# A change to a kernel

A Trainium2 kernel in raw Bass. Each change is traced through the code before it is run; then its result is given, and at the end why.

## The inputs

From the reference program:

~~~python
kernel_name = 'mk_prb_d2_jaxref_r8_d1cbe7'
~~~

The reference program's inputs, by name, type and shape:

~~~text
L0_attn_tokens: float32 [8, 512, 128]
L0_attn_wq: float32 [8, 128, 64]
L0_attn_wk: float32 [8, 128, 64]
L0_attn_wv: float32 [8, 128, 64]
L0_attn_wo: float32 [8, 64, 128]
L0_attn_w_lr: float32 [128, 2]
L0_attn_w_target: float32 [128, 128]
L0_attn_w_gates: float32 [128, 8]
L0_attn_rms_w: float32 [128]
L0_ffn_gate_w: float32 [16, 128]
L0_ffn_gate_bias: float32 [16]
L0_ffn_w1: float32 [16, 64, 128]
L0_ffn_w2: float32 [16, 128, 64]
L0_ffn_w3: float32 [16, 64, 128]
L0_ffn_ws1: float32 [64, 128]
L0_ffn_ws2: float32 [128, 64]
L0_ffn_ws3: float32 [64, 128]
L1_attn_Wq: float32 [128, 128]
L1_attn_Wk: float32 [128, 128]
L1_attn_Wv: float32 [128, 128]
L1_attn_Wo: float32 [128, 128]
L1_ffn_Wqkv: float32 [6, 128, 3072]
L1_ffn_q_scale: float32 [6, 64]
L1_ffn_k_scale: float32 [6, 64]
L1_ffn_Wo: float32 [6, 1024, 128]
L1_ffn_ln_g: float32 [6, 128]
L1_ffn_ln_b: float32 [6, 128]
L1_ffn_W1: float32 [6, 128, 682]
L1_ffn_b1: float32 [6, 682]
L1_ffn_W2: float32 [6, 341, 128]
L1_ffn_b2: float32 [6, 128]
~~~

## The kernel

This version passes the check below. Parts that the changes do not touch are left out, as marked.

~~~python
from contextlib import ExitStack
import numpy as np
import concourse.bass as bass
from concourse import mybir
F32 = mybir.dt.float32
BF16 = mybir.dt.bfloat16
ALU = mybir.AluOpType
ACT = mybir.ActivationFunctionType
AX = mybir.AxisListType
P = 128
D = 128
B, N = 8, 512
T = N // P
NEG = -1.0e30
BANKS, BANK = 8, 512
H0, E0 = 8, 64
# ... lines 17 to 19 left out
H1, E1 = 16, 8
HG = 4
DEPTH, HL, EL, WIN = 6, 16, 64, 32
INNER = HL * EL
PAIRSL = INNER // P
DI = int(D * 4 * 2 / 3)
CW = [114, 114, 113]
# ... lines 27 to 30 left out
class Steps:
    def __init__(self, sem, keys, past=()):
        self.sem, self.keys, self.past = sem, list(keys), set(past)
        self.at = {k: n + 1 for n, k in enumerate(self.keys)}
# ... lines 35 to 37 left out
    def prime(self, eng, but=0):
        if self.n > but:
            eng.sem_inc(self.sem, self.n - but)
        self.sent = self.n - but
    def value(self, it, key):
        return (it + 1) * self.n + self.at[key]
    def before(self, it, key):
        return it * self.n + self.at[key]
    def wait(self, eng, it, key):
        if key not in self.past:
            eng.wait_ge(self.sem, self.value(it, key))
    def wait_before(self, eng, it, key):
        if key not in self.past:
            eng.wait_ge(self.sem, self.before(it, key))
    def done(self, ins, key):
        assert self.keys[self.sent % self.n] == key, (key, self.keys[self.sent % self.n])
        self.sent += 1
        ins.then_inc(self.sem, 1)
def settle(eng, passed):
    eng.sem_inc(passed, 1)
class Ring:
    def __init__(self, filled, slots, banks=BANKS):
        self.steps = Steps(filled, [key for key, _ in slots])
        self.banks = banks
        self.index = {key: n for n, (key, _) in enumerate(slots)}
        self.readers = [r for _, r in slots]
    def bank(self, key):
        return self.index[key] % self.banks
    def take(self, pe, it, key):
        n = self.index[key]
        if n >= self.banks:
            for steps, k in self.readers[n - self.banks]:
                steps.wait(pe, it, k)
        else:
            last = max(m for m in range(len(self.readers)) if m % self.banks == n % self.banks)
            for steps, k in self.readers[last]:
                steps.wait_before(pe, it, k)
        return self.bank(key)
# ... lines 76 to 79 left out
        last = max(m for m in range(len(self.readers)) if m % self.banks == n % self.banks)
        return [(steps, steps.at[k]) for steps, k in self.readers[last] if k not in steps.past]
    def take_both(self, pe, it, keys, also=()):
        latest = {}
        for steps, at in [*also, *(one for key in keys for one in self.freed(key))]:
            latest[steps] = max(at, latest.get(steps, at))
        for steps, at in latest.items():
            pe.wait_ge(steps.sem, it * steps.n + at)
        return [self.bank(key) for key in keys]
    def full(self, eng, it, key):
        self.steps.wait(eng, it, key)
        return self.bank(key)
class Chain:
    def __init__(self, eng, sem, n, once=False):
        self.eng, self.sem, self.n, self.sent, self.once = eng, sem, n, 0, once
# ... lines 95 to 101 left out
PARITIES = 2
WK = 2 * WIN
# ... lines 104 to 130 left out
class Shared:
    def __init__(self, nc, ctx):
        def sb(name, shape, dt=F32):
            return ctx.enter_context(nc.sbuf_tensor(name, shape, dt))
        self.ident = sb("ident", [P, P])
        self.identb = sb("identb", [P, P], BF16)
        self.maskc = sb("maskc", [P, P], BF16)
# ... lines 138 to 141 left out
        self.passed = ctx.enter_context(nc.semaphore("passed"))
        self.state = sb("state", [P, B + 1, N + 1])
        self.psum = [ctx.enter_context(nc.psum_tensor(f"psum{b}", [P, BANK], F32)) for b in range(BANKS)]
# ... lines 145 to 151 left out
def wide_heads(extra):
    out = []
    for n in range(UNITS0 + PV_LAG0):
# ... lines 155 to 158 left out
        if n >= PV_LAG0:
            m = n - PV_LAG0
            out.append(("ap", m))
            if m % T == T - 1:
                out.append(("oc", m // T))
        out += extra.get(n, [])
    return out
def narrow_heads(r, scores):
    s = scores + [[]] * (T - len(scores))
    out = s[0] + [("bt", r, 0)] + s[1] + [("bt", r, 1), ("bp", r, 0)] + s[2] + [("bt", r, 2), ("bp", r, 1)]
    return out + s[3] + [("bt", r, 3), ("bp", r, 2), ("bp", r, 3), ("oe", r)]
def scores_of(r):
    return [[("bs", r, i)] for i in reversed(range(T))]
def flat(parts):
    return [step for part in parts for step in part]
# ... lines 174 to 180 stand in the diff
MIXED = [("gs",), ("h1", 0), ("h3", 0), ("ag",), ("ct",), ("cb", 0), ("h1", 1), ("h3", 1), ("cb", 1), ("ab",)]
EXPERT = MIXED + expert_chunks(range(2, CH0 + 1)) + [("nx", 0), ("nx", 1), ("nx", 2), ("y",)]
FIRST = [("nx", 0), ("nx", 1), ("nx", 2)]
HEAD = [("xt",), ("tt",), ("gr",)] + projections() + wide_heads(SPLIT) + EXPERT
# ... lines 185 to 188 left out
NARROW_OUT = [("bo", 3), ("ot",), ("y1",)]
LAST = [("ln",)] + NARROW_IN + NARROW + narrow_heads(3, []) + [("bo", 2)] + NARROW_OUT
PROJECTED = projections()
LOOP = ([("xt",), ("tt",), ("gr",), ("ln",)] + PROJECTED[:7] + [("x1t",)] + PROJECTED[7:9] + [("q1",), ("k1",)]
        + PROJECTED[9:10] + [("v1",), ("bs", 0, 3)] + PROJECTED[10:11] + [("bs", 0, 2)] + PROJECTED[11:]
        + [("bs", 0, 1), ("bs", 0, 0), ("bn", 0)] + NARROW + narrow_heads(3, []) + [("bo", 2)]
        + wide_heads({**SPLIT, 1: [("bo", 3), ("rt", 0)], 3: [("ot",), ("rt", 2)], 5: [("y1",), ("rt", 4)]}) + EXPERT)
class Buffers0:
    def __init__(self, nc, ctx):
        def sb(name, shape, dt=F32):
            return ctx.enter_context(nc.sbuf_tensor(name, shape, dt))
        GR = H0 + EXPERTS
        self.maskc_f, self.maskw_f = sb("maskc_f", [P, P]), sb("maskw_f", [P, 2, WK])
        self.wq, self.wk, self.wv = (sb(n, [P, H0 * E0]) for n in ("wq", "wk", "wv"))
# ... lines 203 to 210 left out
        self.hmq, self.hmk, self.kone = sb("hmq", [P, RANKS]), sb("hmk", [P, RANKS]), sb("kone", [P, RANKS])
# ... lines 212 to 218 left out
        self.xnT, self.tT = sb("xnT", [P, N]), sb("tT", [P, N])
# ... lines 220 to 223 left out
        self.kept = sb("kept", [P, T, EXPERTS])
        self.rank16, self.comb = sb("rank16", [P, T, EXPERTS]), sb("comb", [P, T, EXPERTS])
        self.combT = sb("combT", [EXPERTS, N])
# ... lines 227 to 233 stand in the diff
        self.act1, self.hT = sb("act1", [P, 2, N]), sb("hT", [P, CH0 + 1, N])
        self.x1, self.x1n, self.x1T = sb("x1", [P, T, D]), sb("x1n", [P, T, D]), sb("x1T", [P, N])
        self.qz1, self.kz1 = sb("qz1", [P, RANKS, N]), sb("kz1", [P, RANKS, N])
        self.v1a = sb("v1a", [P, T, H1, 32])
        self.nm = sb("nm", [P, 2, T, P])
        self.pb = sb("pb", [P, 2, RANKS, N])
        self.oz, self.rec1, self.on = sb("oz", [P, 2, N]), sb("rec1", [P, RANKS, T, RANKS]), sb("on", [P, T, D])
        self.oT1, self.sumout = sb("oT1", [P, N]), sb("sumout", [P, T, D])
        self.const_loaded, self.const_made = (ctx.enter_context(nc.semaphore(n)) for n in ("const_loaded", "const_made"))
def pass0(nc, io, sh, ctx):
    buf = Buffers0(nc, ctx)
    for order, trips, first, name in ((FIRST, 1, 0, "n"), (HEAD, 1, 0, "h"), (LOOP, B - 1, 1, "m"), (LAST, 1, B, "l")):
        with ExitStack() as inner:
            mixed_layer(nc, io, sh, buf, inner, order, trips, first, name)
def mixed_layer(nc, io, sh, buf, ctx, order, trips, first, name):
    ident, identb, maskc, state, psum = sh.ident, sh.identb, sh.maskc, sh.state, sh.psum
# ... lines 250 to 258 left out
    qT, kT, v, negmax, prob, probT, sums, rsum = buf.qT, buf.kT, buf.v, buf.negmax, buf.prob, buf.probT, buf.sums, buf.rsum
    gain, gT, oT, act1, hT, x1, x1n, x1T = buf.gain, buf.gT, buf.oT, buf.act1, buf.hT, buf.x1, buf.x1n, buf.x1T
    qz1, kz1, v1a, nm, pb, oz, rec1, on = buf.qz1, buf.kz1, buf.v1a, buf.nm, buf.pb, buf.oz, buf.rec1, buf.on
# ... lines 262 to 267 stand in the diff
        return ctx.enter_context(nc.semaphore(what + "_" + name))
    EVERY = set(FIRST) | set(LOOP)
    def steps(what, step_of):
        found = lambda keys: [x for x in map(step_of, keys) if x is not None]
        keys = found(order)
        return Steps(sem(what) if keys else None, keys, set(found(EVERY)) - set(keys))
    def named(**kinds):
        return lambda key: kinds.get(key[0])
    def placed(*kinds):
        return lambda key: key if key[0] in kinds else None
    def each(kind, n):
        keys = [(key[1:], x) for key in order if key[0] == kind for x in range(n)]
        past = {(key[1:], x) for key in EVERY if key[0] == kind for x in range(n)} - set(keys)
        return keys, past
    def counted(what, kind, n):
        keys, past = each(kind, n)
        return Steps(sem(what) if keys else None, keys, past)
    x_loaded = sem("x_loaded") if ("nx", 0) in has else None
    xr_loaded = sem("xr_loaded") if ("y",) in has else None
    stored = sem("stored") if ("y1",) in has else None
    measured = steps("measured", lambda key: {("nx", 0): "var", ("nx", 1): "ms", ("ln",): "var1"}.get(key))
    normed = steps("normed", lambda key: {("nx", 1): "xn", ("nx", 2): "tn", ("ln",): "x1n"}.get(key))
# ... lines 290 to 293 left out
    turned_v = steps("turned_v", placed("at"))
    maxed_b = counted("maxed_b", "bs", RANKS)
# ... lines 296 to 300 left out
    rooted = steps("rooted", lambda key: {("nx", 0): "rstd", ("nx", 1): "rrms", ("ln",): "rstd1"}.get(key))
    copied = steps("copied", placed("xt", "gr", "q", "k", "v", "x1t", "v1", "ot", "ag", "ct"))
    qspread = steps("qspread", named(q1="q1"))
    exped = counted("exped", "as", 2)
    turned_s = steps("turned_s", placed("at"))
# ... lines 306 to 312 stand in the diff
    def slots_of(key):
        kind, at = key[0], key[1:]
        if kind == "as":
            return [((*key, e), [(exped, (at, e))]) for e in range(2)]
        if kind == "at":
            return [((*key, 0), [(turned_v, key)]), ((*key, 1), [(turned_s, key)])]
        if kind == "bs":
            return [((*key, g), [(maxed_b, (at, g))]) for g in range(RANKS)]
        if kind == "bt":
            return [((*key, g), [(exped_b, (at, g))]) for g in range(RANKS)]
        if kind == "ab":
            return [((*key, p), [(gained, (at, p))]) for p in range(PAIRS0)]
        freed = {"tt": (moved, "tT"), "y": (moved, "x1"), "y1": (moved, "sum"), "q1": (qspread, "q1"), "k1": (kspread, "k1"),
                 "bn": (augmented, key), "bo": (normed_b, key)}
        if kind in freed:
            return [(key, [freed[kind]])]
        if kind in ("xt", "gr", "q", "k", "v", "x1t", "v1", "ot", "ag", "ct"):
# ... lines 330 to 337 left out
    slots = [slot for key in order for slot in slots_of(key)]
    ring = Ring(sem("filled"), slots, BANKS - 1) if slots else None
    acc = psum[ACC]
    before_out = {("oe", r): ("oe", r - 1) for r in range(1, RANKS)}
    before_out.update({("oc", p): ("oc", p - 1) for p in range(1, PAIRS0)})
    before_out["oc", 0] = ("oe", RANKS - 1)
# ... lines 344 to 350 stand in the diff
             (kone, "kone"), (wq1, "wq1"), (wk1, "wk1"), (wv1, "wv1"), (wo1, "wo1")]
    ALL_LOADED = 16 * (len(loads) + 7)
    ALL_MADE = 11
    opening = order is FIRST
    tokens = "s (t p) d -> p (s t) d"
    def each_trip(eng, body):
        if trips == 1:
            body(0, first)
        else:
            with eng.Fori(0, trips) as it:
                body(it, it + first)
    with nc.Block() as block:
        @block.sync
        def _(sp):
            if opening:
                sp.dma_start(xin[:, :, :], io["x"][0:1].rearrange(tokens, p=P)).then_inc(x_loaded, 16)
                for dst, what in loads:
                    sp.dma_start(dst[tuple(slice(None) for _ in dst.shape)], io[what]).then_inc(const_loaded, 16)
# ... lines 369 to 378 left out
            def body(it, s):
                if ("y",) in has:
                    normed.wait_before(sp, it, "xn")
                    settle(sp, passed)
                    following = slice(1, 2) if trips == 1 else bass.ds((s + 1) % B, 1)
                    sp.dma_start(xin[:, :, :], io["x"][following].rearrange(tokens, p=P)).then_inc(x_loaded, 16)
                    moved.wait_before(sp, it, "x1")
                    settle(sp, passed)
                    own = slice(0, 1) if trips == 1 else bass.ds(s, 1)
                    sp.dma_start(xr[:, :, :], io["x"][own].rearrange(tokens, p=P)).then_inc(xr_loaded, 16)
                if ("y1",) in has:
                    moved.wait(sp, it, "sum")
                    settle(sp, passed)
                    done = slice(B - 1, B) if trips == 1 else bass.ds(s - 1, 1)
                    sp.dma_start(io["sums"][done].rearrange(tokens, p=P), sumout[:, :, :]).then_inc(stored, 16)
            each_trip(sp, body)
            if ("y1",) in has:
# ... lines 396 to 414 stand in the diff
                               (gain[:, :, :, :], 0.0), (state[:, :, :], 0.0)):
                nc.gpsimd.memset(dst, value).then_inc(const_made, 1)
            pool.wait_ge(const_made, 7)
            nc.gpsimd.memset(v1a[:, :, :, E1:E1 + 1], 1.0).then_inc(const_made, 1)
            pool.wait_ge(const_loaded, ALL_LOADED)
            nc.gpsimd.tensor_copy(identb[:, :], ident[:, :]).then_inc(const_made, 1)
            nc.gpsimd.tensor_copy(maskc[:, :], buf.maskc_f[:, :]).then_inc(const_made, 1)
            nc.gpsimd.tensor_copy(sh.maskw[:, :, :], buf.maskw_f[:, :, :]).then_inc(const_made, 1)
        @block.tensor
        def _(pe):
# ... lines 425 to 428 left out
            ring.steps.prime(pe)
            outs.prime(pe)
            def take(it, *keys, also=()):
                return [psum[b] for b in ring.take_both(pe, it, keys, also)]
            def turn4(it, key, src):
                ps, = take(it, key)
                for t in range(T):
                    last = nc.tensor.transpose(ps[:, t * P:(t + 1) * P], src(t), ident[:, :])
                ring.steps.done(last, key)
            def product(it, key, lhsT, rhs, m=P):
                ps, = take(it, key)
                ring.steps.done(nc.tensor.matmul(ps[0:m, :], lhsT, rhs, start=True, stop=True), key)
            def free_acc(it, out):
                if out in before_out:
                    evicted.wait(pe, it, before_out[out])
                else:
                    evicted.wait_before(pe, it, ("oc", PAIRS0 - 1))
            def fill(it, key):
# ... lines 447 to 455 left out
                elif kind == "gr":
                    pe.wait_ge(copied.sem, copied.value(it, ("xt",)))
                    pe.wait_ge(moved.sem, moved.value(it, "tT"))
                    settle(pe, passed)
                    ps, = take(it, key)
# ... lines 461 to 465 left out
                    ring.steps.done(last, key)
                elif kind in ("q", "k"):
                    w = wq if kind == "q" else wk
                    product(it, key, w[:, at[0] * P:(at[0] + 1) * P], tT[:, :])
                elif kind == "v":
# ... lines 471 to 477 stand in the diff
                    for e in range(2):
                        rows = slice(64 * e, 64 * e + 64)
                        nc.tensor.matmul(banks[e][:, 0:nk], qT[rows, p, i * P:(i + 1) * P], kT[rows, p, 0:nk],
                                         start=True, stop=False)
                    for e in range(2):
                        ring.steps.done(nc.tensor.matmul(banks[e][:, i * P:nk], identb[:, :], maskc[:, :],
                                                         start=False, stop=True), (*key, e))
                elif kind == "at":
                    p, i, nk = unit(at[0])
                    for e in range(2):
                        pe.wait_ge(exped.sem, exped.value(it, (at, e)))
                        settle(pe, passed)
                        ps, = take(it, (*key, e))
                        for j in range(i + 1):
                            last = nc.tensor.transpose(ps[:, j * P:(j + 1) * P],
                                                       prob[:, at[0] % PROBS0, e, j * P:(j + 1) * P], ident[:, :])
# ... lines 494 to 500 stand in the diff
                        pe.wait_ge(copied.sem, copied.value(it, ("v", T - 1)))
                        settle(pe, passed)
# ... lines 503 to 516 stand in the diff
                    settle(pe, passed)
                    turn4(it, key, lambda t: gain[:, t, :, :].rearrange("p b h -> p (b h)"))
                elif kind == "ab":
                    pe.wait_ge(copied.sem, copied.value(it, ("ag",)))
                    settle(pe, passed)
                    banks = take(it, *((*key, p) for p in range(PAIRS0)))
                    for p in range(PAIRS0):
                        rows = slice(32 * p, 32 * p + 32)
                        ring.steps.done(nc.tensor.matmul(banks[p][:, :], sel0[rows, :], gT[rows, :], start=True, stop=True),
                                        (*key, p))
                elif kind == "ct":
                    pe.wait_ge(routed.sem, routed.value(it, "comb"))
                    settle(pe, passed)
                    ps, = take(it, key)
                    for t in range(T):
                        last = nc.tensor.transpose(ps[0:EXPERTS, t * P:(t + 1) * P], comb[:, t, :], ident[:, :])
                    ring.steps.done(last, key)
# ... lines 534 to 536 left out
                elif kind == "cb":
                    if at[0] == 0:
                        pe.wait_ge(copied.sem, copied.value(it, ("ct",)))
                        settle(pe, passed)
                    product(it, key, sel[:, at[0], :], combT[:, :])
                elif kind == "y":
                    pe.wait_ge(gained.sem, gained.value(it, ((), PAIRS0 - 1)))
                    pe.wait_ge(gated.sem, gated.value(it, CH0))
                    settle(pe, passed)
                    ps, = take(it, key)
                    for t in range(T):
# ... lines 548 to 550 left out
                        for c in range(CH0 + 1):
                            m = chunk(c)
                            last = nc.tensor.matmul(yt, hT[0:m, c, t * P:(t + 1) * P], w2[0:m, c, :],
                                                    start=False, stop=(c == CH0))
                    ring.steps.done(last, key)
                elif kind == "x1t":
                    pe.wait_ge(normed.sem, normed.value(it, "x1n"))
                    settle(pe, passed)
                    turn4(it, key, lambda t: x1n[:, t, :])
                elif kind == "q1":
                    pe.wait_ge(copied.sem, copied.value(it, ("x1t",)))
# ... lines 562 to 565 left out
                elif kind == "v1":
                    ps, = take(it, key)
# ... lines 568 to 570 left out
                    ring.steps.done(last, key)
                elif kind == "bs":
                    r, i = at
                    nk = (i + 1) * P
                    if (r, i) == (0, T - 1):
                        pe.wait_ge(qspread.sem, qspread.value(it, "q1"))
                        pe.wait_ge(kspread.sem, kspread.value(it, "k1"))
                        settle(pe, passed)
                    banks = take(it, *((*key, g) for g in range(RANKS)))
                    for g in range(RANKS):
                        rows = slice(32 * g, 32 * g + 32)
                        nc.tensor.matmul(banks[g][:, 0:nk], qz1[rows, r, i * P:(i + 1) * P], kz1[rows, r, 0:nk],
                                         start=True, stop=False)
                    for g in range(RANKS):
                        ring.steps.done(nc.tensor.matmul(banks[g][:, i * P:nk], identb[:, :], maskc[:, :],
                                                         start=False, stop=True), (*key, g))
                elif kind == "bn":
                    r = at[0]
                    pe.wait_ge(maxed_b.sem, maxed_b.value(it, ((r, 0), RANKS - 1)))
                    settle(pe, passed)
                    turn4(it, key, lambda t: nm[:, r % 2, t, :])
                elif kind == "bt":
                    r, j = at
                    if j == 0:
                        pe.wait_ge(augmented.sem, augmented.value(it, ("bn", r)))
                        settle(pe, passed)
# ... lines 597 to 604 stand in the diff
                        free_acc(it, ("oe", r))
                        settle(pe, passed)
# ... lines 607 to 613 stand in the diff
                                                pb[:, j % 2, g, 0:N - j * P],
                                                start=(j == 0), stop=(j == T - 1), skip_group_check=True)
                    if j == T - 1:
                        outs.done(last, ("oe", r))
# ... lines 618 to 622 left out
                elif kind == "ot":
                    pe.wait_ge(normed_b.sem, normed_b.value(it, ("bo", RANKS - 1)))
                    settle(pe, passed)
                    turn4(it, key, lambda t: on[:, t, :])
                elif kind == "y1":
                    pe.wait_ge(copied.sem, copied.value(it, ("ot",)))
                    settle(pe, passed)
                    ps, = take(it, key)
# ... lines 631 to 633 left out
                    ring.steps.done(last, key)
            def body(it, s):
                for key in order:
                    fill(it, key)
            each_trip(pe, body)
        @block.scalar
        def _(act):
            for one in (rooted, copied, qspread, exped, turned_s, exped_b, evicted, silued):
                one.prime(act)
# ... lines 643 to 645 left out
            chain = Chain(act, rlink, sum(key in (("nx", 0), ("nx", 1), ("ln",)) for key in order))
            nc.scalar.preload_act_table_set(LN_EXP)
            def full(it, key):
                return psum[ring.full(act, it, key)]
            def rsqrt(it, key, out, tmp, src, scale, eps):
                chain.link(it, nc.scalar.activation(tmp, src, ACT.Ln, bias=eps[:, 0:1], scale=scale))
                rooted.done(nc.scalar.activation(out, tmp, ACT.Exp, scale=-0.5), key)
            def read(it, key):
# ... lines 654 to 663 left out
                elif kind == "xt":
                    copied.done(nc.scalar.copy(xnT[:, :], full(it, key)[:, :]), key)
                elif kind == "gr":
                    ps = full(it, key)
                    copied.done(nc.scalar.activation(egr[:, :, :], ps[:, 0:T * GR].rearrange("p (t c) -> p t c", t=T),
                                                     ACT.Exp, scale=-1.0), key)
                elif kind == "q":
                    copied.done(nc.scalar.activation(qT[:, at[0], :], full(it, key)[:, :], ACT.Copy,
                                                     scale=float(E0) ** -0.5), key)
                elif kind == "k":
                    copied.done(nc.scalar.copy(kT[:, at[0], :], full(it, key)[:, :]), key)
                elif kind == "v":
                    copied.done(nc.scalar.copy(v[:, at[0], :], full(it, key)[:, :]), key)
                elif kind == "as":
                    p, i, nk = unit(at[0])
                    for e in range(2):
                        maxed.wait(act, it, (at, e))
                        settle(act, passed)
                        exped.done(nc.scalar.activation(prob[:, at[0] % PROBS0, e, 0:nk], full(it, (*key, e))[:, 0:nk], ACT.Exp,
                                                        bias=negmax[:, at[0], e:e + 1],
# ... lines 684 to 690 stand in the diff
                elif kind == "ag":
                    copied.done(nc.scalar.copy(gT[:, :], full(it, key)[:, :]), key)
                elif kind == "ct":
                    copied.done(nc.scalar.copy(combT[:, :], full(it, key)[0:EXPERTS, :]), key)
                elif kind == "h1":
# ... lines 696 to 699 left out
                    silued.done(nc.scalar.activation(act1[0:m, c % 2, :], full(it, key)[0:m, :], ACT.Silu), c)
                    if c == CH0:
                        nc.scalar.preload_act_table_set(LN_EXP)
                elif kind == "x1t":
                    copied.done(nc.scalar.copy(x1T[:, :], full(it, key)[:, :]), key)
                elif kind == "q1":
                    ps = full(it, key)
                    for r in range(RANKS):
                        last = nc.scalar.activation(qz1[:, r, :], ps[:, :], ACT.Copy, scale=hmq[:, r:r + 1])
                    qspread.done(last, "q1")
                elif kind == "v1":
                    ps = full(it, key)[:, :].rearrange("p (t h e) -> p t h e", t=T, h=H1)
                    copied.done(nc.scalar.copy(v1a[:, :, :, 0:E1], ps), key)
                elif kind == "bt":
                    r, j = at
                    for g in range(RANKS):
                        exped_b.done(nc.scalar.activation(pb[:, j % 2, g, 0:N - j * P], full(it, (*key, g))[:, 0:N - j * P],
                                                          ACT.Exp), (at, g))
                elif kind == "oe":
                    outs.wait(act, it, key)
                    evicted.done(nc.scalar.copy(oz[:, at[0] % 2, :], acc[:, :]), key)
                elif kind == "ot":
                    copied.done(nc.scalar.copy(oT1[:, :], full(it, key)[:, :]), key)
            mv_of = lambda m: m[:, :, 1]
            def body(it, s):
                for key in order:
                    read(it, key)
                chain.end()
            each_trip(act, body)
        @block.vector
        def _(dve):
            for one in (measured, normed, moved, routed, kspread, maxed, turned_v, maxed_b, augmented, normed_b, multiplied,
                        gated, gained):
                one.prime(dve)
# ... lines 734 to 738 left out
            def full(it, key):
                return psum[ring.full(dve, it, key)]
            def moments(it, src, stats, mv, key):
                for t in range(T):
                    last = V.bn_stats(stats[:, t, :], src[:, t, :])
# ... lines 744 to 748 left out
            def normalize(it, dst, src, mv, scale, key, root, norm):
                measured.wait(dve, it, key)
                rooted.wait(dve, it, root)
                for t in range(T):
                    last = V.tensor_scalar(dst[:, t, :], src[:, t, :], mv[:, t, 0:1], scale[:, t:t + 1],
                                           ALU.subtract, ALU.mult)
                normed.done(last, norm)
            def rank(it, values, gt, eq, tie, out, n):
                other = values.unsqueeze(2).to_broadcast([P, T, n, n])
                own = values.unsqueeze(3).to_broadcast([P, T, n, n])
                V.tensor_tensor(gt, other, own, ALU.is_gt)
                yield
                chain.link(it, V.tensor_tensor(eq, other, own, ALU.is_equal))
                yield
                chain.link(it, V.tensor_tensor(eq, eq, tie[:, :, :].unsqueeze(1).to_broadcast([P, T, n, n]), ALU.mult))
# ... lines 764 to 766 left out
                chain.link(it, V.tensor_reduce(out[:, :, :], gt, AX.X, ALU.add))
            def route(it):
                score = sig[:, :, H0:GR]
                chain.link(it, V.tensor_tensor(biased[:, :, :], score,
                                               gbias[:, :].unsqueeze(1).to_broadcast([P, T, EXPERTS]), ALU.add))
# ... lines 772 to 779 left out
                wide = lambda a: a[:, :, :].rearrange("p t g -> p (t g)").unsqueeze(2).to_broadcast(groups)
# ... lines 781 to 788 left out
            def work(it, s, key):
# ... lines 790 to 793 left out
                elif key == ("nx", 1):
                    if ring is not None:
                        ring.steps.wait(dve, it, ("tt",))
# ... lines 797 to 810 left out
                elif kind == "tt":
                    moved.done(V.tensor_scalar(tT[:, :], full(it, key)[:, :], rmsw[:, 0:1], None, ALU.mult), "tT")
# ... lines 813 to 822 left out
                elif kind == "as":
                    p, i, nk = unit(at[0])
                    for e in range(2):
                        maxed.done(V.tensor_reduce(negmax[:, at[0], e:e + 1], full(it, (*key, e))[:, 0:nk],
# ... lines 827 to 833 stand in the diff
                    chain.link(it, V.reciprocal(rsum[:, :, :], sums[:, :, :]))
                    wide = [P, T, PAIRS0, H0]
                    moved.done(V.tensor_tensor(gain[:, :, :, 0:H0], rsum[:, :, :].unsqueeze(2).to_broadcast(wide),
                                               sig[:, :, 0:H0].unsqueeze(2).to_broadcast(wide), ALU.mult), "gain")
                elif kind == "ab":
                    for p in range(PAIRS0):
                        evicted.wait(dve, it, ("oc", p))
                        settle(dve, passed)
                        gained.done(V.tensor_tensor(oT[:, p, :], full(it, (*key, p))[:, :], oT[:, p, :], ALU.mult), (at, p))
                elif kind == "cb":
# ... lines 844 to 846 left out
                    ps = full(it, ("h3", c))
# ... lines 848 to 850 left out
                    gated.done(V.tensor_tensor(hT[:, c, :], full(it, key)[:, :], act1[:, c % 2, :], ALU.mult), c)
                elif key == ("h3", CH0):
# ... lines 853 to 855 left out
                    gated.done(V.tensor_tensor(hT[0:m, CH0, :], full(it, key)[0:m, :], act1[0:m, CH0 % 2, :], ALU.mult), CH0)
                elif kind == "y":
                    dve.wait_ge(xr_loaded, (it + 1) * 16)
                    settle(dve, passed)
                    moved.done(V.tensor_tensor(x1[:, :, :], full(it, key)[:, :].rearrange("p (t d) -> p t d", t=T),
# ... lines 861 to 866 left out
                elif kind == "k1":
                    ps = full(it, key)
                    for r in range(RANKS):
                        last = V.tensor_scalar(kz1[:, r, :], ps[:, :], hmk[:, r:r + 1], kone[:, r:r + 1], ALU.mult, ALU.add)
                    kspread.done(last, "k1")
                    copied.wait(dve, it, ("x1t",))
                    settle(dve, passed)
                    own = slice(B - 1, B) if trips == 1 else bass.ds(s - 1, 1)
                    V.tensor_copy(state[0:D // 2, own, 0:N].rearrange("p s n -> p (s n)"), x1T[0:D // 2, :])
                    V.tensor_copy(state[D // 2:D, own, 1:N + 1].rearrange("p s n -> p (s n)"), x1T[D // 2:D, :])
                elif kind == "bs":
                    r, i = at
                    for g in range(RANKS):
                        col = 32 * g + E1 * ((r + 1) % RANKS)
                        maxed_b.done(V.tensor_reduce(nm[:, r % 2, i, col:col + 1], full(it, (*key, g))[:, 0:(i + 1) * P],
                                                     AX.X, ALU.max, negate=True), (at, g))
                elif kind == "bn":
                    r = at[0]
                    augmented.done(V.tensor_tensor(qz1[:, r, :], full(it, key)[:, :], qz1[:, r, :], ALU.add), key)
                elif kind == "bo":
                    r = at[0]
                    src = full(it, key)[:, :].rearrange("p (t g c) -> p t g c", t=T, g=RANKS)
                    chain.link(it, V.reciprocal(rec1[:, r, :, :], src[:, :, :, E1]))
                    heads = on[:, :, :].rearrange("p t (g r e) -> p t g r e", g=RANKS, r=RANKS)
                    normed_b.done(V.tensor_tensor(heads[:, :, :, r, :], src[:, :, :, 0:E1],
                                                  rec1[:, r, :, :].unsqueeze(3).to_broadcast([P, T, RANKS, E1]), ALU.mult), key)
                elif kind == "y1":
                    ps = full(it, key)
# ... lines 895 to 899 left out
            def body(it, s):
                for key in order:
                    work(it, s, key)
                chain.end()
            each_trip(dve, body)
# ... lines 905 to 908 left out
class Buffers:
    def __init__(self, nc, ctx):
        def sb(name, shape, dt=F32):
            return ctx.enter_context(nc.sbuf_tensor(name, shape, dt))
# ... lines 913 to 919 left out
        self.xw = sb("xw", [P, N + 1])
        self.xm = sb("xm", [P, N + 1])
        self.least = sb("least", [P, 1])
# ... lines 923 to 928 left out
        self.kTl = sb("kTl", [P, PAIRSL, WIN + N])
# ... lines 930 to 944 left out
def transformer(nc, io, sh, buf, ctx, order):
    last_part = order is OF_LAST
    ident, identb, maskw, state, psum = sh.ident, sh.identb, sh.maskw, sh.state, sh.psum
    wqkv, wol, w1l, w2l, b1l, lng, lnb, b2l = buf.wqkv, buf.wol, buf.w1l, buf.w2l, buf.b1l, buf.lng, buf.lnb, buf.b2l
    qks, rot, rots, xw, xm, sq, ss, ssc = buf.qks, buf.rot, buf.rots, buf.xw, buf.xm, buf.sq, buf.ss, buf.ssc
    least = buf.least
# ... lines 951 to 956 left out
    def steps(name, step_of):
        found = lambda keys: [x for x in map(step_of, keys) if x is not None]
        keys = found(order)
        return Steps(sem(name), keys, set(found(BODY)) - set(keys))
# ... lines 961 to 990 left out
    link, rlink, passed = sem("linkl"), sem("rlinkl"), sh.passed
    def readers(key):
        kind, at = key[0], key[1:]
# ... lines 994 to 1016 left out
    ring = Ring(sem("filledl"), [(key, readers(key)) for key in order if key[0] not in ("n", "w", "sa", "oa")])
# ... lines 1018 to 1025 left out
    with nc.Block() as block:
        @block.sync
        def _(sp):
# ... lines 1029 to 1046 left out
            def move_values(it, t):
                vcopied.wait(sp, it, (t, 1))
                settle(sp, passed)
                ring.steps.wait(sp, it, ("o", (t + 2) % T, 1))
# ... lines 1051 to 1071 left out
            with sp.Fori(0, DEPTH) as l:
# ... lines 1073 to 1076 left out
                ring.steps.wait(sp, it, ("y",))
# ... lines 1078 to 1089 left out
                for j, key in enumerate([("qk", T - 1, j) for j in range(4)] + [("v", T - 1, j) for j in range(2)]):
                    ring.steps.wait(sp, it + B - 1, key)
# ... lines 1092 to 1098 left out
        def _(pool):
# ... lines 1100 to 1102 left out
            def work(it, s, key):
                kind, at = key[0], key[1:]
                if kind == "qk":
# ... lines 1106 to 1108 left out
                    own = halves(cs[:, t % 2, j, 0, :])
                    summed_rot.done(nc.gpsimd.tensor_tensor(own, own, halves(cs[:, t % 2, j, 1, :])[:, :, ::-1, :],
                                                            ALU.add), at)
                elif kind == "n":
                    t = at[0]
                    rooted.wait(pool, it, t)
                    for j in range(4):
                        ring.steps.wait(pool, it, ("t", (t - 1) % T, j))
# ... lines 1117 to 1121 left out
                elif key == ("v", T - 1, 1):
                    left.wait_before(pool, it, "state")
                    ring.steps.wait(pool, it, key)
# ... lines 1125 to 1141 left out
            nc.gpsimd.memset(least[:, :], 1e-24).then_inc(made, 1)
            nc.gpsimd.tensor_copy(xw[:, :], state[:, 0, :]).then_inc(fetched.sem, 1)
            pool.wait_ge(rot_loaded, 48)
            with pool.Fori(0, DEPTH) as l:
                parts.wait_before(pool, l * B, pieces[-1])
                for a in range(2):
                    for b in (2 * a, 2 * a + 1):
                        nc.gpsimd.tensor_tensor(
                            rots[:, b, :, :], rot[:, b, :, :],
                            qks[:, a, bass.ds(l, 1), :].to_broadcast([P, T, EL]), ALU.mult).then_inc(scaled, 1)
# ... lines 1152 to 1156 left out
        def _(pe):
            ring.steps.prime(pe)
            pe.wait_ge(made, 10)
            def score_half(t, banks, pairs):
                last = [None, None]
                for c in pairs:
                    for w in range(4):
                        for p in range(PARITIES):
                            rows = slice(64 * p, 64 * p + 64)
# ... lines 1166 to 1171 left out
            def output_half(t, banks, blocks):
                last = [None, None]
                for k in blocks:
                    for w in range(4):
                        for half in range(2):
                            for p in range(PARITIES):
                                c = 2 * k + half
                                rows = slice(64 * p, 64 * p + 64)
# ... lines 1180 to 1184 left out
            def fill(it, l, s, key):
# ... lines 1186 to 1189 left out
                if kind == "sa":
                    turned_k = (tcopied, tcopied.n + tcopied.at[t, 3])
                    banks = [psum[b] for b in ring.take_both(pe, it, [("s", t, p) for p in range(PARITIES)], [turned_k])]
# ... lines 1193 to 1203 left out
                if kind == "oa":
# ... lines 1205 to 1208 left out
                    banks = [psum[b] for b in ring.take_both(pe, it, [("o", t, p) for p in range(PARITIES)])]
# ... lines 1210 to 1222 left out
                if kind in ("qk", "v"):
# ... lines 1224 to 1226 left out
                    col = (4 if kind == "v" else 0) * BANK + at[1] * BANK
# ... lines 1228 to 1255 left out
                elif kind in ("gate", "up"):
                    if key == ("gate", 0):
                        affine.wait(pe, it, "x2T")
                    col = (DI if kind == "gate" else 0) + sum(CW[:t])
# ... lines 1260 to 1275 left out
        def _(act):
# ... lines 1277 to 1281 left out
            def read(it, l, s, key):
# ... lines 1283 to 1313 left out
                elif kind == "t":
                    src = ps[:, :].rearrange("p (c n) -> p c n", n=P)
# ... lines 1316 to 1450 left out
    def sb(name, shape, dt=F32):
        return ctx.enter_context(nc.sbuf_tensor(name, shape, dt))
    def sem(name):
        return ctx.enter_context(nc.semaphore(name))
    xf, sums, out = sb("xf", [P, N]), sb("sums_in", [P, T, D]), sb("outs", [P, T, D])
    straight, turned, added, loaded, stored = (sem(n) for n in ("straight", "turned", "added", "loaded", "stored2"))
    passed = sh.passed
# ... lines 1458 to 1523 left out
def masks():
    q, k = np.arange(P)[:, None], np.arange(P)[None, :]
    causal = np.where(k <= q, 0.0, NEG)
    r, own = np.arange(WK)[None, :], q % WIN
    later = np.where((own <= r) & (r <= own + WIN), 0.0, NEG)
    first = np.where((q < WIN) & (r < WIN), NEG, later)
    return causal.astype(np.float32), np.stack([first, later], 1).astype(np.float32)
def kernel(**inputs):
# ... lines 1532 to 1539 left out
    row = np.arange(P)
# ... lines 1541 to 1543 left out
    earlier = lambda n: np.tril(np.ones((n, n), f), -1)
# ... lines 1545 to 1572 left out
    io["sums"] = nc.dram_tensor("sums", (B, N, D), F32, kind="Internal").ap()
# ... lines 1574 to 1576 left out
~~~

## The check

Each version is built for the chip and then run in the instruction-level simulator with its race detector on. The run must end, and the outputs must be finite and agree with the reference within bounds. A version can fail by a data race, a semaphore race, a deadlock, NaN or inf, wrong values, a read of memory that it has not written, or a refusal by the build. The simulator fills memory that was never written with NaN and refuses most reads of bytes that still belong to an earlier tile. The race detector takes semaphore waits and drains, with what follows from them, as order. Queue order serves between TensorE's matmuls and transposes, except in the row-tile case below; on another engine it does not order a compute instruction's write after an earlier compute instruction's read, whatever the distance. It also counts as data races, when nothing orders them, two engines on one PSUM bank and 32-partition quadrant, reads included; two matmuls from different row tiles of one tiling mode into one bank and quadrant; and two Pool instructions in which different Q7 cores both read or both write the same 16 partitions, the cores being counted from each operand's start partition. A wait on an engine's compute instruction covers its earlier compute instructions. Most reads of SBUF or PSUM bytes last written under another tensor's name are refused, padding included.

## Change 1, to the kernel above

~~~diff
--- before.py
+++ after.py
@@ -174,7 +174,7 @@
 ROUTE = 13
 UNITS0 = PAIRS0 * T
 TURN_LAG0, PV_LAG0 = 2, 3
-PROBS0, PROBTS0 = 3, 2
+PROBS0 = 3
 RANKS = 4
 ACC = BANKS - 1
 SPLIT = {n + 1: [("rt", n)] for n in range(ROUTE)}
@@ -227,7 +227,7 @@
         self.qT, self.kT = sb("qT", [P, PAIRS0, N]), sb("kT", [P, PAIRS0, N])
         self.v = sb("v", [P, T, H0 * E0])
         self.negmax = sb("negmax", [P, UNITS0, 2])
-        self.prob, self.probT = sb("prob", [P, PROBS0, 2, N]), sb("probT", [P, PROBTS0, 2, N])
+        self.prob, self.probT = sb("prob", [P, PROBS0, 2, N]), sb("probT", [P, T, N])
         self.sums, self.rsum = sb("psums", [P, T, H0]), sb("rsum", [P, T, H0])
         self.gain, self.gT = sb("gain", [P, T, PAIRS0, 32]), sb("gT", [P, N])
         self.oT = sb("oT", [P, PAIRS0, N])
@@ -262,6 +262,7 @@
     oT1, sumout = buf.oT1, buf.sumout
     gt16 = hT[:, 0:2, :].rearrange("p c n -> p (c n)").rearrange("p (t a b) -> p t a b", t=T, a=EXPERTS)
     eq16 = hT[:, 2:4, :].rearrange("p c n -> p (c n)").rearrange("p (t a b) -> p t a b", t=T, a=EXPERTS)
+    turned_probs = [probT, hT[:, 5:5 + T, :]]
     GR = H0 + EXPERTS
     has = set(order)
     def sem(what):
@@ -306,7 +307,6 @@
     exped_b = counted("exped_b", "bt", RANKS)
     evicted = steps("evicted", placed("oe", "oc"))
     silued = steps("silued", lambda key: key[1] if key[0] == "h1" else None)
-    cut = steps("cut", lambda key: ("bp", *key[1:]) if key[0] == "bt" else None)
     outs = steps("outs", lambda key: ("oe", key[1]) if key[0] == "bp" and key[2] == T - 1
                  else ("oc", key[1] // T) if key[0] == "ap" and key[1] % T == T - 1 else None)
     link, rlink, passed = sem("link"), sem("rlink"), sh.passed
@@ -344,7 +344,8 @@
     def chunk(c):
         return P if c < CH0 else INTER
     def unit(n):
-        p, i = divmod(n, T)
+        p, back = divmod(n, T)
+        i = T - 1 - back
         return p, i, (i + 1) * P
     loads = [(ident, "ident"), (buf.maskc_f, "maskc"), (buf.maskw_f, "maskw"), (wq, "wq0"), (wk, "wk0"), (wv, "wv0"),
              (wo, "wo0"), (rmsw, "rmsw"), (w1, "w1"), (w3, "w3"), (sel, "sel"), (sel0, "sel0"), (hmq, "hmq"), (hmk, "hmk"),
@@ -396,19 +397,7 @@
                 sp.wait_ge(stored, 16 * trips + 16)
         @block.gpsimd
         def _(pool):
-            cut.prime(pool)
-            def body(it, s):
-                for key in order:
-                    if key[0] == "bt":
-                        j = key[2]
-                        pool.wait_ge(exped_b.sem, exped_b.value(it, (key[1:], RANKS - 1)))
-                        settle(pool, passed)
-                        own = pb[:, j % 2, :, 0:P]
-                        cut.done(nc.gpsimd.affine_select(own, own, [[0, RANKS], [1, P]], ALU.is_ge, zero, 0, -1), ("bp", *key[1:]))
             if not opening:
-                if cut.keys:
-                    zero = nc.gpsimd.to_reg(0.0)
-                    each_trip(pool, body)
                 return
             for dst, value in ((eps5[:, :], 1e-5), (epst[:, :], float(np.finfo(np.float32).eps)),
                                (sh.lnt[:, :], LN_TINY_HALF), (v1a[:, :, :, :], 0.0), (nm[:, :, :, :], 0.0),
@@ -471,7 +460,7 @@
                     product(it, key, tT[:, at[0] * P:(at[0] + 1) * P], wv[:, :])
                 elif kind == "as":
                     p, i, nk = unit(at[0])
-                    if i == 0:
+                    if i == T - 1:
                         pe.wait_ge(copied.sem, copied.value(it, ("k", p)))
                         settle(pe, passed)
                     banks = take(it, (*key, 0), (*key, 1))
@@ -494,7 +483,7 @@
                         ring.steps.done(last, (*key, e))
                 elif kind == "ap":
                     p, i, nk = unit(at[0])
-                    if i == 0:
+                    if i == T - 1:
                         free_acc(it, ("oc", p))
                         settle(pe, passed)
                     if at[0] == 0:
@@ -503,14 +492,12 @@
                     pe.wait_ge(turned_v.sem, turned_v.value(it, ("at", at[0])))
                     pe.wait_ge(turned_s.sem, turned_s.value(it, ("at", at[0])))
                     settle(pe, passed)
-                    for j in range(i + 1):
-                        for e in range(2):
-                            h = 2 * p + e
-                            last = nc.tensor.matmul(acc[64 * e:64 * e + 64, i * P:(i + 1) * P],
-                                                    v[:, j, h * E0:(h + 1) * E0],
-                                                    probT[:, at[0] % PROBTS0, e, j * P:(j + 1) * P],
-                                                    start=(i == 0 and j == 0), stop=(j == i), skip_group_check=True)
-                    if i == T - 1:
+                    for e in range(2):
+                        h = 2 * p + e
+                        last = nc.tensor.matmul(acc[64 * e:64 * e + 64, i * P:N], v[:, i, h * E0:(h + 1) * E0],
+                                                turned_probs[e][:, i, i * P:N], start=(i == T - 1), stop=(i == 0),
+                                                skip_group_check=True)
+                    if i == 0:
                         outs.done(last, ("oc", p))
                 elif kind == "ag":
                     pe.wait_ge(moved.sem, moved.value(it, "gain"))
@@ -597,8 +584,11 @@
                     banks = take(it, *((*key, g) for g in range(RANKS)))
                     for g in range(RANKS):
                         rows = slice(32 * g, 32 * g + 32)
-                        ring.steps.done(nc.tensor.matmul(banks[g][:, 0:N - j * P], kz1[rows, r, j * P:(j + 1) * P],
-                                                         qz1[rows, r, j * P:N], start=True, stop=True), (*key, g))
+                        nc.tensor.matmul(banks[g][:, 0:N - j * P], kz1[rows, r, j * P:(j + 1) * P], qz1[rows, r, j * P:N],
+                                         start=True, stop=False)
+                    for g in range(RANKS):
+                        ring.steps.done(nc.tensor.matmul(banks[g][:, 0:P], maskc[:, :], identb[:, :],
+                                                         start=False, stop=True), (*key, g))
                 elif kind == "bp":
                     r, j = at
                     if j == 0:
@@ -607,7 +597,7 @@
                     if at == (0, 0):
                         pe.wait_ge(copied.sem, copied.value(it, ("v1",)))
                         settle(pe, passed)
-                    pe.wait_ge(cut.sem, cut.value(it, key))
+                    pe.wait_ge(exped_b.sem, exped_b.value(it, (at, RANKS - 1)))
                     settle(pe, passed)
                     for g in range(RANKS):
                         last = nc.tensor.matmul(acc[32 * g:32 * g + 32, j * P:N], v1a[:, j, 4 * g + r, :],
@@ -684,7 +674,11 @@
                                                         accum_out=sums[:, i, 2 * p + e:2 * p + e + 1]), (at, e))
                 elif kind == "at":
                     p, i, nk = unit(at[0])
-                    turned_s.done(nc.scalar.copy(probT[:, at[0] % PROBTS0, 1, 0:nk], full(it, (*key, 1))[:, 0:nk]), key)
+                    if i == T - 1 and p:
+                        outs.wait(act, it, ("oc", p - 1))
+                        settle(act, passed)
+                    src = full(it, (*key, 1))[:, 0:nk].rearrange("p (j n) -> p j n", n=P)
+                    turned_s.done(nc.scalar.copy(turned_probs[1][:, 0:i + 1, i * P:nk], src), key)
                 elif kind == "oc":
                     outs.wait(act, it, key)
                     evicted.done(nc.scalar.copy(oT[:, at[0], :], acc[:, :]), key)
@@ -827,7 +821,11 @@
                                                    AX.X, ALU.max, negate=True), (at, e))
                 elif kind == "at":
                     p, i, nk = unit(at[0])
-                    turned_v.done(V.tensor_copy(probT[:, at[0] % PROBTS0, 0, 0:nk], full(it, (*key, 0))[:, 0:nk]), key)
+                    if i == T - 1 and p:
+                        outs.wait(dve, it, ("oc", p - 1))
+                        settle(dve, passed)
+                    src = full(it, (*key, 0))[:, 0:nk].rearrange("p (j n) -> p j n", n=P)
+                    turned_v.done(V.tensor_copy(turned_probs[0][:, 0:i + 1, i * P:nk], src), key)
                 elif kind == "gs":
                     exped.wait(dve, it, ((UNITS0 - 1,), 1))
                     settle(dve, passed)
~~~

### Trace

1. The hunks in order.
- Constants and `Buffers0`: `PROBTS0` goes; `probT` becomes `[P, T, N]`.
- `turned_probs = [probT, hT[:, 5:5 + T, :]]`: head e=1's transposed probabilities live in `hT`.
- The semaphore `cut` is gone.
- `unit(n)` now gives i = 3, 2, 1, 0 within a pair.
- Pool body with `affine_select` on `pb` is removed.
- `as`/`ap` first-unit tests become `i == T - 1`.
- `ap`: one matmul per head, columns `i * P:N` of `acc`.
- `bt`: a mask matmul is added per bank g.
- `bp`: waits `exped_b` instead of `cut`.
- `at` on ACT and DVE: new destination layout, plus a wait on `outs` at i=3 for p>0.

2. Space and bounds. `probT` was 2·2·512·4 = 8192 bytes per partition and is now 4·512·4 = 8192, so no growth. `hT` is `[P, CH0 + 1, N]`, and the slice 5:9 needs CH0 ≥ 8. `gt16` packs T·EXPERTS² = 1024 elements, so EXPERTS is 16. The values of CH0 and INTER are in left-out lines; nothing printed contradicts 8. `gt16` and `eq16` use chunks 0 to 3. Any use of chunk 4 or above by the left-out route lines cannot be seen.

3. `as` with descending i. For unit 0, i=3, nk=512: the score matmul covers `banks[e][:, 0:512]`, and the mask lands on 384:512. For unit 3, i=0, nk=128: mask on 0:128. The wait on `copied` for `("k", p)` sits under `i == T - 1`, which is unit 4p, the first of the pair, so it still precedes all reads of `kT`. `negmax[:, at[0], e]` is indexed by unit, `sums[:, i, 2p+e]` by row block; each is written once per trip, and `gs` waits for the last one, `((UNITS0 - 1,), 1)`.

4. `at` layout. For i=3 the bank holds four blocks j=0..3 of 128 columns; the view `[P, 4, 128]` is copied to `turned[:, 0:4, 384:512]`. For i=2, `[P, 3, 128]` goes to `[:, 0:3, 256:384]`. For i=0, `[P, 1, 128]` goes to `[:, 0:1, 0:128]`. Shapes agree. Both engines may read PSUM, and the output is fp32 SBUF with partitions from dim 0.

5. `ap` values. i=3 reads `turned[e][:, 3, 384:512]`, written by unit i=3. i=2 reads `[:, 2, 256:512]`, written by units 3 and 2. i=0 reads `[:, 0, 0:512]`, written by all four. Row index is the key block, columns the queries, and `v[:, i]` is the matching key block. Every byte is written first, and the sum over key blocks at or before the query is complete.

6. Does accumulation start correctly, with the first matmul covering only 128 columns? `start=(i == T - 1)` is set once per head half. The Trainium skill (PSUM page) states that such a matmul clears the bits over the whole 2 KiB bank for the quadrants written. e=0 covers quadrants 0 and 1, e=1 covers 2 and 3. At i=2, columns 256:384 have clear bits and are overwritten, while 384:512 are set and are added to. At i=0, 0:128 is overwritten and the rest added. The two heads share no quadrant. This closes on the bit rule.

7. `outs` and `free_acc`. `outs.done(last, ("oc", p))` at i=0 is unit 4p+3, which matches the key `key[1] % T == T - 1` in the `outs` lambda, so the assert in `done` holds. `free_acc` at i=3 is unit 4p, before the overwriting matmul.

8. Overwrite of `turned` by the next pair. `at(4p)` is at n=4p+2, `ap(4p-1)` also at n=4p+2 but later on PE. Without a wait, ACT and DVE could write rows still to be read. The line `outs.wait(act, it, ("oc", p - 1))`, and its DVE twin, close it for p ≥ 1. For p=0, the previous trip's `ap(UNITS0 - 1)` lies before PE's `at(0)`, and `full` waits on that later PE instruction. Inside a pair, `ap` of i' reads columns from i'·128 upward, while later `at` writes columns below that: disjoint.

9. Can those waits deadlock? At n=6 (p=1), ACT waits for `ap(3)`. PE issues `at(4)` for both e, needing `exped` of unit 4, done at n=4, and banks whose readers are seven slots back; four slots are taken per n, so the holder belongs to an earlier n. `ap(3)` then needs `turned_v` and `turned_s` of unit 3, both from n=5. Nothing there needs ACT's or DVE's copy of `at(4)`. `evicted` for `("oc", 0)` is wanted by `ap(4)` at n=7, after ACT has passed. No cycle. Only PE increments `outs`.

10. `hT` sharing between engines. ACT writes chunks 5 to 8 at `at`. The previous trip's PE `y` reads these, and DVE `gated` wrote them. PE `y` waited for `gated`, and ACT's `full` on a later PE fill covers `y`. In the other direction, DVE's `h3` writes wait on `("h3", c)` filled by PE after every `ap`, and PE had waited for `turned_s`. Both directions are ordered, and the bytes stay under the one name `hT`.

11. `bt` mask. `matmul(banks[g][:, 0:P], maskc, identb)` gives maskc transposed: entry [k, q] is 0 for k ≤ q and NEG otherwise. Bank columns 0:128 are queries of block j against key block j, the diagonal. Exp then gives 0, the value `affine_select` had filled in. Four K=32 matmuls go to four banks, then K=128 ones; the two into one bank are of different tile sizes, hence not row tiles of one mode, and `bs` has the same form. Completion is signalled on the mask matmul, which is later in PE order.

12. Removed waits: `cut` carried Pool's write of `pb` after `exped_b`. Now `bp` waits `exped_b.value(it, (at, RANKS - 1))`, ACT's last write of that slot. Reuse of `pb[:, 0]`: PE order is bt0, bt1, bp0, bt2, so ACT's exp of bt2 waits for a fill behind bp0. bt3 comes behind bp1, and the next rank's bt0 and bt1 behind bp2 and bp3. No printed use of `cut` or `zero` remains. Pool's constant setup still runs for `FIRST`.

13. `prob` reuse: `as(n)` writes slot n%3 after PE's fill of `as(n)`, behind `at(n-3)` issued at n-1. Ordered as before.

14. Weighing: no fault found. The riskiest new access is the pair-crossing write of `turned_probs`, closed by `outs.wait(..., ("oc", p - 1))`; the residual doubt is an unseen use of `hT` chunks 5 to 8. The forecast is a pass.

Verdict before the run: it passes the check (chance of passing: 87 in 100).

### Result

The version passed the check. It also gave the right result on a Trainium2 chip.

## Why change 1 passed

A near version failed with a data race:

~~~text
PsumBankConflict: PSUM bank conflict (core 0): PE WRITE(psum6) and the earlier PE WRITE(psum6) both use PSUM bank 6, partitions 0-31, and nothing orders them: the earlier instruction is PE instruction #397 and engine PE is only synchronized with PE instructions through #387. PSUM collision: two Tensor Engine matmuls from different row tiles (stationary operands at SBUF partitions 0 and 32, tiling mode 32x128) write the same PSUM bank quadrant (partitions 0-127 and 0-127) without ordering. The PE array runs different row tiles of one tiling mode concurrently; on trn2 this is NRT error 1004 (PSUM_COLLISION) at 4 or more fp32 columns per matmul and silently wrong sums at 1-2 columns.
[cut]
~~~

From that version to this one (the hunks that bear on the fault; 12 others are left out):

~~~diff
--- before.py
+++ after.py
@@ -194,7 +194,4 @@
         + [("bs", 0, 1), ("bs", 0, 0), ("bn", 0)] + NARROW + narrow_heads(3, []) + [("bo", 2)]
         + wide_heads({**SPLIT, 1: [("bo", 3), ("rt", 0)], 3: [("ot",), ("rt", 2)], 5: [("y1",), ("rt", 4)]}) + EXPERT)
-def heads_in_bank(key):
-    tiles = key[2] + 1 if key[0] == "bs" else T - key[2]
-    return {1: 4, 2: 2}.get(tiles, 1)
 class Buffers0:
     def __init__(self, nc, ctx):
@@ -280,7 +278,6 @@
         return lambda key: key if key[0] in kinds else None
     def each(kind, n):
-        count = (lambda key: RANKS // heads_in_bank(key)) if kind in ("bs", "bt") else (lambda key: n)
-        keys = [(key[1:], x) for key in order if key[0] == kind for x in range(count(key))]
-        past = {(key[1:], x) for key in EVERY if key[0] == kind for x in range(count(key))} - set(keys)
+        keys = [(key[1:], x) for key in order if key[0] == kind for x in range(n)]
+        past = {(key[1:], x) for key in EVERY if key[0] == kind for x in range(n)} - set(keys)
         return keys, past
     def counted(what, kind, n):
@@ -321,7 +318,7 @@
             return [((*key, 0), [(turned_v, key)]), ((*key, 1), [(turned_s, key)])]
         if kind == "bs":
-            return [((*key, b), [(maxed_b, (at, b))]) for b in range(RANKS // heads_in_bank(key))]
+            return [((*key, g), [(maxed_b, (at, g))]) for g in range(RANKS)]
         if kind == "bt":
-            return [((*key, b), [(exped_b, (at, b))]) for b in range(RANKS // heads_in_bank(key))]
+            return [((*key, g), [(exped_b, (at, g))]) for g in range(RANKS)]
         if kind == "ab":
             return [((*key, p), [(gained, (at, p))]) for p in range(PAIRS0)]
@@ -568,17 +564,15 @@
                         pe.wait_ge(kspread.sem, kspread.value(it, "k1"))
                         settle(pe, passed)
-                    per = heads_in_bank(key)
-                    banks = take(it, *((*key, b) for b in range(RANKS // per)))
+                    banks = take(it, *((*key, g) for g in range(RANKS)))
                     for g in range(RANKS):
-                        rows, first = slice(32 * g, 32 * g + 32), g % per * nk
-                        nc.tensor.matmul(banks[g // per][:, first:first + nk], qz1[rows, r, i * P:(i + 1) * P], kz1[rows, r, 0:nk],
-                                         start=True, stop=False, skip_group_check=True)
-                    for b, bank in enumerate(banks):
-                        own = bank[:, 0:per * nk].rearrange("p (h n) -> p h n", h=per)[:, :, i * P:nk]
-                        ring.steps.done(nc.tensor.matmul(own, identb[:, :], maskc[:, :].unsqueeze(1).to_broadcast([P, per, P]),
-                                                         start=False, stop=True, skip_group_check=True), (*key, b))
+                        rows = slice(32 * g, 32 * g + 32)
+                        nc.tensor.matmul(banks[g][:, 0:nk], qz1[rows, r, i * P:(i + 1) * P], kz1[rows, r, 0:nk],
+                                         start=True, stop=False)
+                    for g in range(RANKS):
+                        ring.steps.done(nc.tensor.matmul(banks[g][:, i * P:nk], identb[:, :], maskc[:, :],
+                                                         start=False, stop=True), (*key, g))
                 elif kind == "bn":
                     r = at[0]
-                    pe.wait_ge(maxed_b.sem, maxed_b.value(it, ((r, 0), 0)))
+                    pe.wait_ge(maxed_b.sem, maxed_b.value(it, ((r, 0), RANKS - 1)))
                     settle(pe, passed)
                     turn4(it, key, lambda t: nm[:, r % 2, t, :])
@@ -588,14 +582,12 @@
                         pe.wait_ge(augmented.sem, augmented.value(it, ("bn", r)))
                         settle(pe, passed)
-                    per, nq = heads_in_bank(key), N - j * P
-                    banks = take(it, *((*key, b) for b in range(RANKS // per)))
+                    banks = take(it, *((*key, g) for g in range(RANKS)))
                     for g in range(RANKS):
-                        rows, first = slice(32 * g, 32 * g + 32), g % per * nq
-                        nc.tensor.matmul(banks[g // per][:, first:first + nq], kz1[rows, r, j * P:(j + 1) * P],
-                                         qz1[rows, r, j * P:N], start=True, stop=False, skip_group_check=True)
-                    for b, bank in enumerate(banks):
-                        own = bank[:, 0:per * nq].rearrange("p (h n) -> p h n", h=per)[:, :, 0:P]
-                        ring.steps.done(nc.tensor.matmul(own, maskc[:, :], identb[:, :].unsqueeze(1).to_broadcast([P, per, P]),
-                                                         start=False, stop=True, skip_group_check=True), (*key, b))
+                        rows = slice(32 * g, 32 * g + 32)
+                        nc.tensor.matmul(banks[g][:, 0:N - j * P], kz1[rows, r, j * P:(j + 1) * P], qz1[rows, r, j * P:N],
+                                         start=True, stop=False)
+                    for g in range(RANKS):
+                        ring.steps.done(nc.tensor.matmul(banks[g][:, 0:P], maskc[:, :], identb[:, :],
+                                                         start=False, stop=True), (*key, g))
                 elif kind == "bp":
                     r, j = at
~~~

In `bt` the score matmuls use `kz1[rows, r, j * P:(j + 1) * P]` with `rows = slice(32 * g, 32 * g + 32)`, so the four heads are four row tiles of one tiling mode. Each writes `banks[g]`, its own PSUM bank, so no two share a bank and quadrant. `bs` does the same. The added mask matmul contracts over all 128 partitions, a different tiling mode, and follows in TensorE order.

The near version used `banks[g // per]` with `heads_in_bank`, which gives 2 for two tiles and 4 for one. Heads 0 and 1 then wrote different columns of one bank from stationary partitions 0 and 32. The message says exactly that: psum6, mode 32x128, unordered. It does not name the key; a packed `bs` such as `("bs", 0, 1)`, which precedes every `bt` in `LOOP`, is the likely pair. Disjoint columns do not help. The rule is in the message and in the Trainium skill's PSUM page.

The other risk is the new `probT`/`hT` layout. Pair p's first `at` overwrites rows that pair p-1's `ap` reads; `outs.wait(act, it, ("oc", p - 1))` and its DVE twin order it. A version without them was not run. In `acc`, `start=(i == T - 1)` fires once per head half, and the halves occupy different quadrants.

The trace in hindsight. The forecast was right. Step 11 decided it against the near fault: "Four K=32 matmuls go to four banks". Steps 6 and 8 closed the accumulation and the pair crossing. Step 9 is false in one count: "four slots are taken per n". `at` starts only at n = 2 and `as` ends at n = `UNITS0 - 1`, so n = 0 and 1 and the two n after the last `as` have only two slots from `as` and `at`. In `LOOP`, `wide_heads` also places `("bo", 3)`, `("ot",)` and `("y1",)` at n = 1, 3 and 5, so three are taken at n = 1 and five at n = 3 and 5. The seven-slot distance still reaches an earlier n at n=6, so its finding stands. Step 2 rested on left-out lines for `CH0` and for other uses of `hT`; the pass settles both doubts for the checker, and the correct chip run agrees.

To carry over. When matmuls with 32-partition stationary operands at different start partitions are regrouped or gain a mask matmul, check that each row tile still has its own PSUM bank, or that a wait or an explicit drain orders the two. Disjoint columns and TensorE queue order do not make two row tiles of one tiling mode safe in one bank and quadrant.
